# A change to a kernel

A Trainium2 kernel in raw Bass. Each change is traced through the code before it is run; then its result is given, and at the end why.

## The inputs

From the reference program:

~~~python
kernel_name = 'mk_adaln_d1_jaxref_r4_c55e5d'
_drawn_inputs = setup_inputs
def setup_inputs(seed: int=0):
    np.random.seed(seed)
    _w = jnp.asarray
    def _L0_attn_setup():
        import jax, jax.numpy as jnp
        import numpy as np
        B, T = (4, 512)
        D_MODEL = 256
        N_HEADS = 8
        HEAD_DIM = 64
        KV_LRANK = 64
        def _orthogonalize_per_head(w):
            chunks = w.reshape(N_HEADS, HEAD_DIM, D_MODEL)
            def ns(m):
                A = m @ m.T
                Bm = 1.5 * jnp.eye(HEAD_DIM, dtype=m.dtype) - 0.5 * A
                return Bm @ m
            return jax.vmap(ns)(chunks).reshape(w.shape)
        key = jax.random.key(seed)
        ks = jax.random.split(key, 6)
        def lin(k, out_dim, in_dim):
            bound = 1.0 / np.sqrt(in_dim)
            return jax.random.uniform(k, (out_dim, in_dim), jnp.float32, -bound, bound)
        Wq = _orthogonalize_per_head(lin(ks[0], N_HEADS * HEAD_DIM, D_MODEL))
        return {'x': jax.random.normal(ks[1], (B, T, D_MODEL), jnp.float32), 'Wq': Wq, 'Wkv_down': lin(ks[2], KV_LRANK, D_MODEL), 'Wk_up': lin(ks[3], N_HEADS * HEAD_DIM, KV_LRANK), 'Wv_up': lin(ks[4], N_HEADS * HEAD_DIM, KV_LRANK), 'Wo': lin(ks[5], D_MODEL, N_HEADS * HEAD_DIM)}
    _L0_attn_in = _L0_attn_setup()
    def _L0_ffn_setup():
        import jax, jax.numpy as jnp
        import numpy as np
        R = 64
        key = jax.random.key(seed)
        k1, k2, k3 = jax.random.split(key, 3)
        B, S, D_IN, D_OUT = (8, 1024, 256, 256)
        x = jax.random.normal(k1, (B, S, D_IN), dtype=jnp.float32)
        weight = jax.random.normal(k2, (D_OUT, D_IN), dtype=jnp.float32) * (1.0 / np.sqrt(D_IN))
        disha = jax.random.normal(k3, (R, D_OUT), dtype=jnp.float32) * 0.01
        return {'x': x, 'weight': weight, 'disha': disha}
    _L0_ffn_in = _L0_ffn_setup()
    _L0_c = _w((lambda *s: np.random.randn(*s).astype(np.float32) * 0.05)(16, 256))
    _L0_wmod = _w((lambda *s: np.random.randn(*s).astype(np.float32) * 0.05)(256, 6 * 256) * 256 ** (-0.5))
    _d = {'L0_attn_x': _L0_attn_in['x'], 'L0_attn_Wq': _L0_attn_in['Wq'], 'L0_attn_Wkv_down': _L0_attn_in['Wkv_down'], 'L0_attn_Wk_up': _L0_attn_in['Wk_up'], 'L0_attn_Wv_up': _L0_attn_in['Wv_up'], 'L0_attn_Wo': _L0_attn_in['Wo'], 'L0_ffn_weight': _L0_ffn_in['weight'], 'L0_ffn_disha': _L0_ffn_in['disha'], 'L0_c': _L0_c, 'L0_wmod': _L0_wmod}
    _x0 = _d['L0_attn_x']
    _d['L0_attn_x'] = jax.random.normal(jax.random.fold_in(jax.random.key(seed), 1), (16, 1024, 256), dtype=_x0.dtype)
    del _x0
    return _d
def setup_inputs(seed=0):
    import zlib
    import numpy as np
    out = dict(_drawn_inputs(seed))
    spreads = {}
    factors = {'L0_attn_Wq': 8.0,
     'L0_attn_Wkv_down': 8.0,
     'L0_attn_Wk_up': 8.0,
     'L0_attn_Wv_up': 8.0,
     'L0_attn_Wo': 8.0,
     'L0_ffn_weight': 5.997,
     'L0_ffn_disha': 37.496}
    for name, (base, spread) in spreads.items():
        noise = np.random.default_rng([zlib.crc32(name.encode()), seed]).standard_normal(out[name].shape)
        drawn = base * np.exp(spread * noise) if base else spread * noise
        out[name] = jnp.asarray(drawn.astype(out[name].dtype))
    for name, factor in factors.items():
        out[name] = (out[name] * factor).astype(out[name].dtype)
    return out
~~~

## The kernel

This version passes the check below. Parts that the changes do not touch are left out, as marked.

~~~python
from contextlib import ExitStack
import concourse.bass as bass
from concourse import mybir
P = 128
ALU = mybir.AluOpType
ACT = mybir.ActivationFunctionType
AX_X = mybir.AxisListType.X
F32 = mybir.dt.float32
F32R = mybir.dt.float32r
B, T, D = 16, 1024, 256
H, HD, R = 8, 64, 64
PAIRS = H // 2
HALF = T // 2
NT = T // P
NF = D // P
STEPS = H * NT
SCALE = float(HD) ** -0.5
EPS = 1e-5
GATE_FLOOR = 0.25
CHUNKS = 4
CT = NT // CHUNKS
RING = 4
ADDS = NT - 1
GROUPS = STEPS // NT
CUTS = 4
CUT = HALF // CUTS
MIX_LAG = CUTS
MIXED = 2
MAX_LAG = 48
STATS_STEPS = (2, 2, 3, 3, 4, 5, 6, 7)
APPLY_STEPS = (5, 8)
GATE_STEPS = ((1, 11), (3, 14), (7, 15))
PLAN = {
    "query": (34, 44, 54, 60, STEPS, STEPS + 2, STEPS + 4, STEPS + 6),
    "norm_t": (8, 10, 12, 14),
    "latent": (20, 22),
    "values_t": (30, 58),
    "mixed_hi": (12, 20, 34, 44),
    "mixed_lo": (13, 21, 35, 45),
    "out_proj": (16, 18, 24, 28, 38, 40, 48, 50),
    "norm2_t": (26, 36, 46, 56),
    "h2_split": (27, 37, 47, 57),
    "ffn": (32, 42, 52, 62),
}
def step_of(kind, i):
    if kind in PLAN:
        return PLAN[kind][i]
    return {
        "max_row": STEPS - 4 + NT * i,
        "denominator": NT * (i + 1) + 3,
    }[kind]
LAST = {
# ... lines 53 to 55 left out
    "norm2_t": (10, 13, 16, 18),
# ... lines 57 to 59 left out
BANK_A = {"norm_t": (2 * NF, 1), "values_t": (2, 1), "max_row": (GROUPS, 1), "denominator": (GROUPS, 0), "norm2_t": (CHUNKS, -1)}
BANK_B = {"latent": (2, 1), "query": (2 * PAIRS, 1), "out_proj": (NT, -1), "ffn": (CHUNKS, -1)}
class Count:
    def __init__(self, i, per, base):
        self.i, self.per, self.base = i, per, base
    def __add__(self, k):
        if isinstance(k, Count):
            return Count(self.i, self.per + k.per, self.base + k.base)
        return Count(self.i, self.per, self.base + k)
    def __sub__(self, k):
        return self + -k
    def __mul__(self, k):
        return Count(self.i, self.per * k, self.base * k)
    __radd__, __rmul__ = __add__, __mul__
    def value(self):
        return self.i * self.per + self.base
def value(n):
    return n.value() if isinstance(n, Count) else n
class Slot:
    def __init__(self, c, par, has_n=True, has_c=True, has_o=True):
        self.c, self.n, self.o = c, c + 1, c - 1
        self.par = par
        self.has_n, self.has_c, self.has_o = has_n, has_c, has_o
        self.lists = [self._pieces(x) for x in (BANK_A, BANK_B)]
    def _batch(self, which):
        return {1: (self.n, self.has_n), 0: (self.c, self.has_c), -1: (self.o, self.has_o)}[which]
    def step(self, kind, i):
        if kind in LAST and not self.has_c:
            return LAST[kind][i]
        return step_of(kind, i)
    def _pieces(self, bank):
        found = []
        for rank, (kind, (count, which)) in enumerate(bank.items()):
            for i in range(count):
                s = self.step(kind, i)
                w = which
                if s >= STEPS:
                    s, w = s - STEPS, which - 1
                batch, there = self._batch(w)
                if there:
                    found.append((s, rank, kind, i, w))
        return sorted(found)
    def at(self, s):
        return [(kind, i, bank, self._batch(w)[0], w) for bank, pieces in enumerate(self.lists)
                for (t, _, kind, i, w) in pieces if t == s]
    def before(self, bank):
        if isinstance(self.c, int):
            return sum(len(flagged(c).lists[bank]) for c in range(-1, self.c))
        return (self.c - 1) * len(self.lists[bank]) + flagged(1).before(bank)
    def through(self, bank, kind, i):
        names = [(k, j) for (_, _, k, j, _) in self.lists[bank]]
        return self.before(bank) + names.index((kind, i))
    def max_bank(self, m, ps_max, ps_scores):
        return ps_scores if not self.has_c and self.has_n and m % 2 else ps_max
    def max_item(self, s):
        if s >= MAX_LAG:
            return (self.n, s - MAX_LAG) if self.has_n else None
        return (self.c, STEPS - MAX_LAG + s) if self.has_c else None
def flagged(c):
    return Slot(c, c % 2, has_n=c + 1 < B, has_c=0 <= c < B, has_o=c > 0)
def first(z):
    return isinstance(z.n, int) and z.n == 0
def run_slots(eng, body):
    body(flagged(-1))
    body(flagged(0))
    with eng.Fori(0, (B - 2) // 2) as i:
        for u in range(2):
            body(Slot(Count(i, 2, 1 + u), (1 + u) % 2))
    body(flagged(B - 1))
    body(flagged(B))
def need(eng, sem, count):
    if isinstance(count, Count):
        assert count.base > 0, "a wait inside the loop is against zero at first"
    if isinstance(count, Count) or count > 0:
        eng.wait_ge(sem, value(count))
def need_alone(eng, sem, count):
    need(eng, sem, count)
    eng.nop(nofuse=True)
def adaln_block(nc, x, wq, wkv_down, wk_up, wv_up, wo, weight, disha, c, wmod, out):
    gates_dram = nc.dram_tensor("gates_scratch", [B, 2 * D], F32, kind="Internal").ap()
    with ExitStack() as ctx:
        def sb(name, shape, dt=F32):
            return ctx.enter_context(nc.sbuf_tensor(name, shape, dt))
        def psum(name, shape):
            return ctx.enter_context(nc.psum_tensor(name, shape, F32))
        def sem(name):
            return ctx.enter_context(nc.semaphore(name))
# ... lines 147 to 159 left out
        w_ffn = sb("w_ffn", [P, NF, D])
        mod_cols = sb("mod_cols", [P, B, 8])
        w_out_gated = sb("w_out_gated", [P, PAIRS, D])
        w_out_hi = sb("w_out_hi", [P, PAIRS, D], F32R)
        w_out_lo = sb("w_out_lo", [P, PAIRS, D], F32R)
        w_ffn_hi = sb("w_ffn_hi", [P, NF, D], F32R)
        w_ffn_lo = sb("w_ffn_lo", [P, NF, D], F32R)
        mod1 = sb("mod1", [P, 4])
        mod2 = sb("mod2", [P, 4])
        x_in = sb("x_in", [P, NT, D])
        stats1 = sb("stats1", [P, NT, 6])
        moments1 = sb("moments1", [P, NT, 2])
        rstd1 = sb("rstd1", [P, 3, NT])
# ... lines 173 to 179 left out
        query = sb("query", [P, H, T], F32R)
# ... lines 181 to 188 left out
        mixed_hi = sb("mixed_hi", [P, PAIRS, CT * P], F32R)
        mixed_lo = sb("mixed_lo", [P, PAIRS, CT * P], F32R)
        x_mid = [sb(f"x_mid{i}", [P, CT, D]) for i in range(CHUNKS)]
# ... lines 192 to 195 left out
        h2_t = sb("h2_t", [P, NF, CT * P])
        h2_hi = sb("h2_hi", [P, NF, CT * P], F32R)
        h2_lo = sb("h2_lo", [P, NF, CT * P], F32R)
        gates = h2_t[:, :, :]
        w_ffn_gated = x_norm2[:, :, :]
# ... lines 201 to 214 left out
        s_gate = [m[0:B, :, :] for m in x_mid]
        def mixed_parts(z, i):
            if not z.has_c and i % 2:
                return [query_m[:, j, :].rearrange("p (k n) -> p k n", k=PAIRS) for j in range(2)]
            return mixed_hi[:, :, :], mixed_lo[:, :, :]
        def group_queries(g):
            p, half = divmod(g, 2)
            return query[:, 2 * p:2 * p + 2, half * HALF:(half + 1) * HALF]
        def normed2(z, g):
            if not z.has_c and g % 2:
                return values[0][:, :, :].rearrange("p k n -> p (k n)").rearrange("p (j d) -> p j d", j=CT)
            return x_norm2[:, :, :]
# ... lines 227 to 238 left out
        gate_steps = sem("gate_steps")
        x_loaded = sem("x_loaded")
        x_mid_loaded = [sem(f"x_mid_loaded{i}") for i in range(CHUNKS)]
        gates_loaded = sem("gates_loaded")
# ... lines 243 to 245 left out
        out_stored = [sem(f"out_stored{i}") for i in range(CHUNKS)]
# ... lines 247 to 250 left out
        full = [sem("a_full"), sem("b_full")]
        a_full, b_full = full
        a_drained = sem("a_drained")
        b_drained = sem("b_drained")
# ... lines 255 to 258 left out
        w_out_hi_done = sem("w_out_hi_done")
        w_out_split = sem("w_out_split")
        mixed_hi_done = sem("mixed_hi_done")
        mixed_split = sem("mixed_split")
        w_ffn_hi_done = sem("w_ffn_hi_done")
        w_ffn_split = sem("w_ffn_split")
        h2_hi_done = sem("h2_hi_done")
        h2_split = sem("h2_split")
# ... lines 267 to 272 left out
        stats1_steps = sem("stats1_steps")
        rstd1_steps = sem("rstd1_steps")
        x_normed = sem("x_normed")
        mod1_set = sem("mod1_set")
        mod2_set = sem("mod2_set")
        gated = sem("gated")
# ... lines 279 to 283 left out
        def _(sp):
# ... lines 285 to 292 left out
            sp.dma_start(x_in[:, :, :], x_v[0]).then_inc(x_loaded, 16)
# ... lines 294 to 299 left out
            def slot(z):
                for s in range(STEPS):
                    if s == 0 and z.has_n:
                        if not first(z):
                            need_alone(sp, a_full, z.before(0))
                            sp.dma_start(x_in[:, :, :], x_v[value(z.n)]).then_inc(x_loaded, 16)
                        else:
                            sp.wait_ge(gate_steps, 3 + CHUNKS)
                            for g in range(CHUNKS):
                                j, cols = g // 2, slice(g % 2 * P, (g % 2 + 1) * P)
                                sp.dma_start(gates_dram[:, g * P:(g + 1) * P], s_gate[g][:, j, cols]).then_inc(out_stored[g], 16)
                            for g in range(CHUNKS):
                                sp.wait_ge(out_stored[g], 16)
                    if s == 1 and z.has_o:
                        need_alone(sp, b_drained, z.before(1))
                        sp.dma_start(gates[:, :, :].rearrange("p k d -> p (k d)"),
                                     gates_dram[bass.ds(value(z.o), 1), :].partition_broadcast(P)).then_inc(gates_loaded, 16)
                        for g in range(CHUNKS):
                            need_alone(sp, out_stored[g], 16 * (z.o + 1))
                            sp.dma_start(x_mid[g][:, :, :], x_v[value(z.o)][:, g * CT:(g + 1) * CT, :]).then_inc(x_mid_loaded[g], 16)
                    if z.has_n and s == step_of("latent", 1) + 2:
                        need_alone(sp, b_drained, z.through(1, "latent", 1) + 1)
                        sp.dma_start(key_lo[1 - z.par][P - 1:P, :].bitcast(F32), ones_row[:, :].bitcast(F32)).then_inc(key_row_set, 16)
                    for j in range(GROUPS):
                        copy, row = STEPS + NT * (j - 1) + 1, step_of("max_row", j) + 1
                        late = row >= STEPS
                        b, there = (z.c, z.has_c) if late else (z.n, z.has_n)
                        if s == copy % STEPS and there:
                            need_alone(sp, scores_ready, 2 * NT * (GROUPS * b + j - 1))
                            if j == 0:
                                need_alone(sp, b_drained, z.through(1, "query", 1) + 1)
                            elif j in (4, 6):
                                need_alone(sp, b_drained, z.through(1, "query", j + 1) + 1)
                            elif j == 2:
                                need_alone(sp, b_drained, z.before(1))
                            sp.dma_start(query_m[:, j % 2, :].rearrange("p (h n) -> p h n", h=2).bitcast(F32),
                                         group_queries(j).bitcast(F32)).then_inc(query_m_copied, 16)
                        if s == row % STEPS and there:
                            need_alone(sp, a_drained, z.through(0, "max_row", j) + 1)
                            need_alone(sp, query_m_copied, 16 * (GROUPS * b + j + 1))
                            need_alone(sp, max_row_set, 16 * (GROUPS * b + j))
                            sp.dma_start(query_m[P - 1:P, j % 2, :].bitcast(F32),
                                         max_row[j % 2][:, :].bitcast(F32)).then_inc(max_row_set, 16)
                    for g in range(CHUNKS):
                        if z.has_o and s == z.step("ffn", g) + 1:
                            need_alone(sp, b_drained, z.through(1, "ffn", g) + 1)
                            sp.dma_start(out_v[value(z.o)][:, g * CT:(g + 1) * CT, :], x_mid[g][:, :, :]).then_inc(out_stored[g], 16)
            run_slots(sp, slot)
            for g in range(CHUNKS):
                sp.wait_ge(out_stored[g], 16 * (B + 1))
        @block.tensor
        def _(pe):
# ... lines 352 to 396 left out
            def project(side, rows, cols):
                products = [(w, h, f) for f in range(NF) for w, h in ((w_in_hi, h_hi), (w_in_hi, h_lo), (w_in_lo, h_hi))]
                for j, (w, h, f) in enumerate(products):
                    last = nc.tensor.matmul(side[:, :], w[:, f, rows], h[:, f, cols],
                                            start=(j == 0), stop=(j == len(products) - 1))
                return last
            def mix(z, s):
                g, k = divmod(s, NT)
                par = z.par
                if k == 0:
                    need(pe, group_mixed, GROUPS * z.c + g - 1)
                for j in range(2):
                    last = nc.tensor.matmul(ps_mix[g % 2][j * R:j * R + R, :], values[par][:, k, :],
                                     probs[:, s % RING, j * HALF:(j + 1) * HALF],
                                     start=(k == 0), stop=(k == NT - 1))
                if k == NT - 1:
                    last.then_inc(group_done, 1)
            def scores(z, s):
                g, k = divmod(s, NT)
                if z.has_c:
                    if k == 0:
                        need(pe, max_row_set, 16 * (GROUPS * z.c + g + 1))
                    if s == 0:
                        need(pe, key_row_set, 16 * (z.c + 1))
                        if isinstance(z.c, int) and z.c == 0:
                            pe.wait_ge(maxima_done, STEPS - MAX_LAG)
                    for j in range(2):
                        need(pe, exps_done, 2 * (STEPS * z.c + s) - 1 + j)
# ... lines 425 to 448 left out
            def side_work(z, s, denominators):
                for kind, i, bank, b, w in z.at(s):
# ... lines 451 to 454 left out
                    if kind == "norm_t":
                        half, f = divmod(i, NF)
                        t0 = half * NT // 2
                        if f == 0:
                            need(pe, x_normed, NT * b + t0 + NT // 2)
# ... lines 460 to 490 left out
                    elif kind == "out_proj":
                        if i == 0:
                            need(pe, w_out_split, b + 1)
# ... lines 494 to 521 left out
            def mixes(z, s):
                if s == 1 and z.has_o:
                    if not z.has_c:
                        need(pe, exps_done, 2 * STEPS * z.c)
                    zo = Slot(z.o, 1 - z.par)
                    for t in range(STEPS - MIXED, STEPS):
                        mix(zo, t)
                if s > 1 and z.has_c and s % MIXED == 1:
                    if s == MIXED + 1:
                        need(pe, a_drained, values_drained(z))
                    for t in range(s - MIXED - 1, s - 1):
                        mix(z, t)
            def slot(z):
                for s in range(STEPS):
                    scores(z, s)
                    maximum(z, s)
                    if s % MIXED == 1:
                        mixes(z, s)
                        side_work(z, s, denominators=True)
                    side_work(z, s, denominators=False)
            def values_drained(z):
                before = flagged(z.c - 1) if isinstance(z.c, int) else Slot(z.c - 1, 1 - z.par)
                if not isinstance(z.c, int):
                    names = [(kind, i) for (_, _, kind, i, _) in before.lists[0]]
                    return z.before(0) - (len(names) - names.index(("values_t", 1)) - 1)
                return before.through(0, "values_t", 1) + 1
            run_slots(pe, slot)
        @block.scalar
        def _(act):
            act.wait_ge(c_loaded, 32)
            nc.scalar.activation(s_silu[:, 0, :, :], s_c, ACT.Exp, scale=-1.0).then_inc(exp_c_made, 1)
            def split_h2(z, g):
                need(act, a_drained, z.through(0, "norm2_t", g) + 1)
                need(act, b_full, z.through(1, "ffn", g - 1) + 1 if g else z.before(1))
                nc.scalar.activation(h2_hi[:, :, :], h2_t[:, :, :], ACT.Copy).then_inc(h2_hi_done, 1)
            act.wait_ge(fold_a_kept, 8)
            nc.scalar.activation(w_in_hi[:, :, :], s_w_in, ACT.Copy).then_inc(w_hi_done, 1)
            def slot(z):
                for s in range(STEPS):
# ... lines 561 to 568 left out
                    if s == GATE_STEPS[1][z.has_c] and z.has_o:
                        need(act, gated, 2 * (z.o + 1))
                        nc.scalar.activation(w_out_hi[:, :, :], w_out_gated[:, :, :], ACT.Copy).then_inc(w_out_hi_done, 1)
                        nc.scalar.activation(w_ffn_hi[:, :, :], w_ffn_gated, ACT.Copy).then_inc(w_ffn_hi_done, 1)
                    for g in range(CHUNKS):
# ... lines 574 to 631 left out
        def _(pool):
# ... lines 633 to 639 left out
            def inverse_root(moments, rstd, steps, count):
                nc.gpsimd.tensor_scalar(rstd[:, 0, :], moments[:, :, 1], EPS, None, ALU.add).then_inc(steps, 1)
                nc.gpsimd.tensor_scalar(rstd[:, 2, :], moments[:, :, 0], -1.0, None, ALU.mult).then_inc(steps, 1)
                need(pool, steps, count + 2)
                n = rstd.shape[2]
                nc.gpsimd.tensor_tensor(out=rstd[:, 1, :], in0=rstd[:, 0, :], in1=minus_half[:, 0:n], op=ALU.pow).then_inc(steps, 1)
                need_alone(pool, steps, count + 3)
            def add_probs(z, s):
                g, k = divmod(s, NT)
                if k == 0:
                    return
                done = ADDS * (GROUPS * z.c + g) + k - 1
                total = prob_sum[g % 2]
                need(pool, exps_done, 2 * (STEPS * z.c + s + 1))
                if k > 1:
                    need(pool, adds_done, done)
                before = probs[:, (s - 1) % RING, :] if k == 1 else total[:, :]
                nc.gpsimd.tensor_tensor(out=total[:, :], in0=before, in1=probs[:, s % RING, :], op=ALU.add).then_inc(adds_done, 1)
            def slot(z):
                for s in range(STEPS):
                    if s == 0 and z.has_o:
                        add_probs(Slot(z.o, 1 - z.par), STEPS - 1)
                    if s > 0 and z.has_c:
                        add_probs(z, s - 1)
                    if s == 0:
                        if z.has_o:
                            need(pool, a_drained, z.before(0))
                            nc.gpsimd.tensor_copy(mod2[:, :], mod_cols[:, bass.ds(value(z.o), 1), 4:8].rearrange("p b k -> p (b k)")).then_inc(mod2_set, 1)
                    if s in APPLY_STEPS and z.has_n:
                        half = APPLY_STEPS.index(s)
                        tiles = slice(half * NT // 2, (half + 1) * NT // 2)
                        need_alone(pool, stats1_steps, 2 * NT * z.n + NT * (half + 1))
                        inverse_root(moments1[:, tiles, :], rstd1[:, :, tiles], rstd1_steps, 3 * (2 * z.n + half))
                        for t in range(NT)[tiles]:
                            nc.gpsimd.tensor_scalar(x_in[:, t, :], x_in[:, t, :], rstd1[:, 2, t:t + 1], rstd1[:, 1, t:t + 1],
                                                    ALU.add, ALU.mult).then_inc(x_normed, 1)
                    if s == APPLY_STEPS[-1] and z.has_n:
                        need(pool, a_drained, z.before(0))
                        if first(z):
                            pool.wait_ge(fold_b_kept, 10)
                        nc.gpsimd.tensor_copy(mod1[:, :], mod_cols[:, bass.ds(value(z.n), 1), 0:4].rearrange("p b k -> p (b k)")).then_inc(mod1_set, 1)
                    if s == GATE_STEPS[0][z.has_c] and z.has_o:
                        need(pool, gates_loaded, 16 * (z.o + 1))
                        need(pool, b_full, z.before(1))
                        nc.gpsimd.tensor_tensor(out=w_out_gated[:, :, :], in0=w_out[:, :, :],
                                                in1=gates[:, 0:1, :].broadcast_to([P, PAIRS, D]), op=ALU.mult).then_inc(gated, 1)
                        nc.gpsimd.tensor_tensor(out=w_ffn_gated[:, :, :], in0=w_ffn[:, :, :],
                                                in1=gates[:, 1:2, :].broadcast_to([P, NF, D]), op=ALU.mult).then_inc(gated, 1)
                    for g in range(CHUNKS):
                        if z.has_o and s == z.step("out_proj", CT * g + CT - 1) + 2:
                            need_alone(pool, stats2_steps, 2 * (NT * z.o + CT * (g + 1)))
                            inverse_root(moments2[g % 2], rstd2[g % 2], rstd2_steps, 3 * (CHUNKS * z.o + g))
                            for j in range(CT):
                                nc.gpsimd.tensor_scalar(normed2(z, g)[:, j, :], x_mid[g][:, j, :], rstd2[g % 2][:, 2, j:j + 1],
                                                        rstd2[g % 2][:, 1, j:j + 1], ALU.add, ALU.mult).then_inc(x_normed2, 1)
            run_slots(pool, slot)
        @block.vector
        def _(dve):
            def statistics(n, t):
                if t == 0:
                    need(dve, x_loaded, 16 * (n + 1))
                nc.vector.bn_stats(stats1[:, t, :], x_in[:, t, :]).then_inc(stats1_steps, 1)
                need_alone(dve, stats1_steps, 2 * (NT * n + t) + 1)
                nc.vector.bn_aggr(moments1[:, t, :], stats1[:, t, :]).then_inc(stats1_steps, 1)
            dve.wait_ge(exp_c_made, 1)
            nc.vector.tensor_scalar(s_silu[:, 1, :, :], s_silu[:, 0, :, :], 1.0, None, ALU.add).then_inc(silu_steps, 1)
            dve.wait_ge(silu_steps, 1)
            nc.vector.reciprocal(s_silu[:, 0, :, :], s_silu[:, 1, :, :]).then_inc(silu_steps, 1)
            dve.wait_ge(silu_steps, 2)
            nc.vector.tensor_tensor(s_silu[:, 2, :, :], s_silu[:, 0, :, :], s_c, ALU.mult).then_inc(silu_steps, 1)
            for t in range(NT):
                statistics(0, t)
# ... lines 712 to 750 left out
            def divide(z, s):
                for lag in range(1, MIX_LAG + 1):
                    for kind, i, bank, b, w in z.at(s - lag):
                        if kind != "denominator":
                            continue
                        if lag == 1:
                            need(dve, a_drained, z.through(bank, kind, i) + 1)
                        cols = slice((lag - 1) * CUT, lag * CUT)
                        nc.vector.reciprocal(recip[:, cols], prob_total[:, cols]).then_inc(recips_done, 1)
                        if lag < MIX_LAG:
                            continue
                        need(dve, recips_done, CUTS * (GROUPS * b + i + 1))
                        need(dve, group_done, GROUPS * b + i + 1)
                        mpar = z.par if w == 0 else 1 - z.par
                        p, half = divmod(i, 2)
                        nc.vector.tensor_tensor(mixed[mpar][:, p, half * HALF:(half + 1) * HALF], ps_mix[i % 2][:, :],
                                                recip[:, :], ALU.mult).then_inc(group_mixed, 1)
            dve.wait_ge(w_hi_done, 1)
            nc.vector.tensor_tensor(w_in_lo[:, :, :], s_w_in, w_in_hi[:, :, :].bitcast(F32), ALU.subtract).then_inc(w_split, 1)
            def slot(z):
                for s in range(STEPS):
                    item = z.max_item(s)
                    if item:
                        b, m = item
                        need(dve, max_scores_ready, STEPS * b + m + 1)
                        nc.vector.tensor_reduce(neg_max[:, m:m + 1], z.max_bank(m, ps_max, ps_scores)[:, :], AX_X, ALU.max, negate=True).then_inc(maxima_done, 1)
                    divide(z, s)
                    if s == GATE_STEPS[2][z.has_c] and z.has_o:
                        need(dve, w_out_hi_done, z.o + 1)
                        nc.vector.tensor_tensor(w_out_lo[:, :, :], w_out_gated[:, :, :], w_out_hi[:, :, :].bitcast(F32),
                                                ALU.subtract).then_inc(w_out_split, 1)
                        need(dve, w_ffn_hi_done, z.o + 1)
                        nc.vector.tensor_tensor(w_ffn_lo[:, :, :], w_ffn_gated, w_ffn_hi[:, :, :].bitcast(F32),
                                                ALU.subtract).then_inc(w_ffn_split, 1)
                    for g in range(CHUNKS):
                        if z.has_o and s == z.step("mixed_lo", g):
                            need(dve, mixed_hi_done, CHUNKS * z.o + g + 1)
                            hi, lo = mixed_parts(z, g)
                            nc.vector.tensor_tensor(lo, mixed[1 - z.par][:, :, g * CT * P:(g + 1) * CT * P],
                                                    hi.bitcast(F32), ALU.subtract).then_inc(mixed_split, 1)
                    for kind, i, bank, b, w in z.at(s - 1):
                        if kind == "norm_t":
# ... lines 793 to 796 left out
                            nc.vector.tensor_tensor(h_lo[:, f, cols], h_whole[:, i % 2, :], h_hi[:, f, cols].bitcast(F32),
                                                    ALU.subtract).then_inc(h_split, 1)
                    for t in range(NT):
                        if z.has_n and not first(z) and s == STATS_STEPS[t]:
                            statistics(z.n, t)
# ... lines 802 to 837 left out
_INS = ['L0_attn_x', 'L0_attn_Wq', 'L0_attn_Wkv_down', 'L0_attn_Wk_up', 'L0_attn_Wv_up', 'L0_attn_Wo',
        'L0_ffn_weight', 'L0_ffn_disha', 'L0_c', 'L0_wmod']
_OUTS = [((B, T, D), 'float32')]
def kernel(**inputs):
# ... lines 842 to 847 left out
    for name in _INS:
        a = _np.ascontiguousarray(inputs[name])
        arrays[f"in_{name}_dram"] = a
        args.append(nc.dram_tensor(f"in_{name}_dram", a.shape, _mybir.dt.from_np(a.dtype), kind="ExternalInput").ap())
    for i, (shape, dtype) in enumerate(_OUTS):
        dt = _mybir.dt.from_np(_np.dtype(dtype))
        args.append(nc.dram_tensor(f"out_{i}_dram", shape, dt, kind="ExternalOutput").ap())
# ... lines 855 to 859 left out
~~~

## The check

Each version is built for the chip and then run in the instruction-level simulator with its race detector on. The run must end, and the outputs must be finite and agree with the reference within bounds. A version can fail by a data race, a semaphore race, a deadlock, NaN or inf, wrong values, a read of memory that it has not written, or a refusal by the build. The simulator fills memory that was never written with NaN and refuses most reads of bytes that still belong to an earlier tile.

## Change 1, to the kernel above

~~~diff
--- before.py
+++ after.py
@@ -27,20 +27,23 @@
 MIX_LAG = CUTS
 MIXED = 2
 MAX_LAG = 48
-STATS_STEPS = (2, 2, 3, 3, 4, 5, 6, 7)
-APPLY_STEPS = (5, 8)
-GATE_STEPS = ((1, 11), (3, 14), (7, 15))
+AHEAD_LOAD, AHEAD_STATS, AHEAD_APPLY = 44, (48, 49, 50, 51), 53
+NEXT_LOAD, NEXT_STATS, NEXT_APPLY = 61, (0, 1, 2, 3), 4
+HALVES = (tuple(range(NT // 2, NT)), tuple(range(NT // 2)))
+OUT_GATES_LOAD, OUT_GATE, OUT_HI, OUT_LO = 44, 52, 54, (56, 59)
+FFN_GATE, FFN_HI, FFN_LO = (1, 8), (3, 9), (7, 11)
 PLAN = {
-    "query": (34, 44, 54, 60, STEPS, STEPS + 2, STEPS + 4, STEPS + 6),
-    "norm_t": (8, 10, 12, 14),
-    "latent": (20, 22),
-    "values_t": (30, 58),
-    "mixed_hi": (12, 20, 34, 44),
-    "mixed_lo": (13, 21, 35, 45),
-    "out_proj": (16, 18, 24, 28, 38, 40, 48, 50),
-    "norm2_t": (26, 36, 46, 56),
-    "h2_split": (27, 37, 47, 57),
-    "ffn": (32, 42, 52, 62),
+    "query": (40, 42, 50, 58, STEPS, STEPS + 2, STEPS + 4, STEPS + 6),
+    "norm_t": (8, 10, 16, 18),
+    "latent": (26, 32),
+    "values_t": (54, 60),
+    "mixed_hi": (8, 16, 24, 40),
+    "mixed_lo": (9, 17, 25, 41),
+    "out_proj": (12, 14, 20, 22, 30, 36, 44, 46),
+    "norm2": (16, 25, 38, 49),
+    "norm2_t": (24, 34, 48, 56),
+    "h2_split": (25, 35, 49, 57),
+    "ffn": (28, 38, 52, 62),
 }
 def step_of(kind, i):
     if kind in PLAN:
@@ -53,33 +56,18 @@
     "mixed_hi": (8, 8, 9, 10),
     "mixed_lo": (8, 8, 10, 11),
     "out_proj": (8, 8, 9, 9, 11, 11, 14, 14),
+    "norm2": (10, 11, 13, 16),
     "norm2_t": (10, 13, 16, 18),
     "h2_split": (11, 14, 16, 18),
     "ffn": (12, 15, 17, 19),
 }
 BANK_A = {"norm_t": (2 * NF, 1), "values_t": (2, 1), "max_row": (GROUPS, 1), "denominator": (GROUPS, 0), "norm2_t": (CHUNKS, -1)}
 BANK_B = {"latent": (2, 1), "query": (2 * PAIRS, 1), "out_proj": (NT, -1), "ffn": (CHUNKS, -1)}
-class Count:
-    def __init__(self, i, per, base):
-        self.i, self.per, self.base = i, per, base
-    def __add__(self, k):
-        if isinstance(k, Count):
-            return Count(self.i, self.per + k.per, self.base + k.base)
-        return Count(self.i, self.per, self.base + k)
-    def __sub__(self, k):
-        return self + -k
-    def __mul__(self, k):
-        return Count(self.i, self.per * k, self.base * k)
-    __radd__, __rmul__ = __add__, __mul__
-    def value(self):
-        return self.i * self.per + self.base
-def value(n):
-    return n.value() if isinstance(n, Count) else n
 class Slot:
-    def __init__(self, c, par, has_n=True, has_c=True, has_o=True):
+    def __init__(self, c, par, has_nn=True, has_n=True, has_c=True, has_o=True):
         self.c, self.n, self.o = c, c + 1, c - 1
         self.par = par
-        self.has_n, self.has_c, self.has_o = has_n, has_c, has_o
+        self.has_nn, self.has_n, self.has_c, self.has_o = has_nn, has_n, has_c, has_o
         self.lists = [self._pieces(x) for x in (BANK_A, BANK_B)]
     def _batch(self, which):
         return {1: (self.n, self.has_n), 0: (self.c, self.has_c), -1: (self.o, self.has_o)}[which]
@@ -103,9 +91,7 @@
         return [(kind, i, bank, self._batch(w)[0], w) for bank, pieces in enumerate(self.lists)
                 for (t, _, kind, i, w) in pieces if t == s]
     def before(self, bank):
-        if isinstance(self.c, int):
-            return sum(len(flagged(c).lists[bank]) for c in range(-1, self.c))
-        return (self.c - 1) * len(self.lists[bank]) + flagged(1).before(bank)
+        return sum(len(flagged(c).lists[bank]) for c in range(-1, self.c))
     def through(self, bank, kind, i):
         names = [(k, j) for (_, _, k, j, _) in self.lists[bank]]
         return self.before(bank) + names.index((kind, i))
@@ -116,22 +102,15 @@
             return (self.n, s - MAX_LAG) if self.has_n else None
         return (self.c, STEPS - MAX_LAG + s) if self.has_c else None
 def flagged(c):
-    return Slot(c, c % 2, has_n=c + 1 < B, has_c=0 <= c < B, has_o=c > 0)
+    return Slot(c, c % 2, has_nn=c + 2 < B, has_n=c + 1 < B, has_c=0 <= c < B, has_o=c > 0)
 def first(z):
-    return isinstance(z.n, int) and z.n == 0
+    return z.n == 0
 def run_slots(eng, body):
-    body(flagged(-1))
-    body(flagged(0))
-    with eng.Fori(0, (B - 2) // 2) as i:
-        for u in range(2):
-            body(Slot(Count(i, 2, 1 + u), (1 + u) % 2))
-    body(flagged(B - 1))
-    body(flagged(B))
+    for c in range(-1, B + 1):
+        body(flagged(c))
 def need(eng, sem, count):
-    if isinstance(count, Count):
-        assert count.base > 0, "a wait inside the loop is against zero at first"
-    if isinstance(count, Count) or count > 0:
-        eng.wait_ge(sem, value(count))
+    if count > 0:
+        eng.wait_ge(sem, count)
 def need_alone(eng, sem, count):
     need(eng, sem, count)
     eng.nop(nofuse=True)
@@ -193,10 +172,10 @@
         moments2 = [sb(f"moments2_{i}", [P, CT, 2]) for i in range(2)]
         rstd2 = [sb(f"rstd2_{i}", [P, 3, CT]) for i in range(2)]
         x_norm2 = sb("x_norm2", [P, CT, D])
+        gates = sb("gates", [P, 2, D])
         h2_t = sb("h2_t", [P, NF, CT * P])
         h2_hi = sb("h2_hi", [P, NF, CT * P], F32R)
         h2_lo = sb("h2_lo", [P, NF, CT * P], F32R)
-        gates = h2_t[:, :, :]
         w_ffn_gated = x_norm2[:, :, :]
         stage = [m[:, :, :].rearrange("p a t -> p (a t)") for m in mixed]
         s_wmod = stage[0][:, 0:3072].rearrange("p (k n) -> p k n", k=NF)
@@ -275,7 +254,8 @@
         x_normed = sem("x_normed")
         mod1_set = sem("mod1_set")
         mod2_set = sem("mod2_set")
-        gated = sem("gated")
+        out_gated = sem("out_gated")
+        ffn_gated = sem("ffn_gated")
         stats2_steps = sem("stats2_steps")
         rstd2_steps = sem("rstd2_steps")
         x_normed2 = sem("x_normed2")
@@ -290,7 +270,8 @@
             sp.dma_start(s_wkv, wkv_down).then_inc(qk_loaded, 16)
             sp.dma_start(s_wo, wo.rearrange("(k p) n -> p k n", p=P)).then_inc(qk_loaded, 16)
             x_v = x.rearrange("b (t p) d -> b p t d", p=P)
-            sp.dma_start(x_in[:, :, :], x_v[0]).then_inc(x_loaded, 16)
+            for tiles in HALVES:
+                sp.dma_start(x_in[:, tiles[0]:tiles[-1] + 1, :], x_v[0][:, tiles[0]:tiles[-1] + 1, :]).then_inc(x_loaded, 16)
             sp.dma_start(s_wmod, wmod.rearrange("(k p) n -> p k n", p=P)).then_inc(wmod_loaded, 16)
             sp.dma_start(s_wv, wv_up.rearrange("(k p) n -> p k n", p=P)).then_inc(out_weights_loaded, 16)
             sp.dma_start(s_weight, weight.rearrange("(k p) n -> p k n", p=P)).then_inc(out_weights_loaded, 16)
@@ -299,24 +280,27 @@
             out_v = out.rearrange("b (t p) d -> b p t d", p=P)
             def slot(z):
                 for s in range(STEPS):
-                    if s == 0 and z.has_n:
-                        if not first(z):
-                            need_alone(sp, a_full, z.before(0))
-                            sp.dma_start(x_in[:, :, :], x_v[value(z.n)]).then_inc(x_loaded, 16)
-                        else:
-                            sp.wait_ge(gate_steps, 3 + CHUNKS)
-                            for g in range(CHUNKS):
-                                j, cols = g // 2, slice(g % 2 * P, (g % 2 + 1) * P)
-                                sp.dma_start(gates_dram[:, g * P:(g + 1) * P], s_gate[g][:, j, cols]).then_inc(out_stored[g], 16)
-                            for g in range(CHUNKS):
-                                sp.wait_ge(out_stored[g], 16)
+                    if s == 0 and first(z):
+                        sp.wait_ge(gate_steps, 3 + CHUNKS)
+                        for g in range(CHUNKS):
+                            j, cols = g // 2, slice(g % 2 * P, (g % 2 + 1) * P)
+                            sp.dma_start(gates_dram[:, g * P:(g + 1) * P], s_gate[g][:, j, cols]).then_inc(out_stored[g], 16)
+                        for g in range(CHUNKS):
+                            sp.wait_ge(out_stored[g], 16)
+                    if s == AHEAD_LOAD and z.has_nn:
+                        need_alone(sp, a_full, z.through(0, "norm_t", 3) + 1)
+                        sp.dma_start(x_in[:, NT // 2:, :], x_v[z.n + 1][:, NT // 2:, :]).then_inc(x_loaded, 16)
+                    if s == NEXT_LOAD and z.has_nn:
+                        need_alone(sp, a_full, z.through(0, "values_t", 1) + 1)
+                        sp.dma_start(x_in[:, 0:NT // 2, :], x_v[z.n + 1][:, 0:NT // 2, :]).then_inc(x_loaded, 16)
+                    if s == OUT_GATES_LOAD and z.has_c:
+                        need_alone(sp, ffn_gated, z.c)
+                        sp.dma_start(gates[:, :, :].rearrange("p k d -> p (k d)"),
+                                     gates_dram[z.c:z.c + 1, :].partition_broadcast(P)).then_inc(gates_loaded, 16)
                     if s == 1 and z.has_o:
-                        need_alone(sp, b_drained, z.before(1))
-                        sp.dma_start(gates[:, :, :].rearrange("p k d -> p (k d)"),
-                                     gates_dram[bass.ds(value(z.o), 1), :].partition_broadcast(P)).then_inc(gates_loaded, 16)
                         for g in range(CHUNKS):
                             need_alone(sp, out_stored[g], 16 * (z.o + 1))
-                            sp.dma_start(x_mid[g][:, :, :], x_v[value(z.o)][:, g * CT:(g + 1) * CT, :]).then_inc(x_mid_loaded[g], 16)
+                            sp.dma_start(x_mid[g][:, :, :], x_v[z.o][:, g * CT:(g + 1) * CT, :]).then_inc(x_mid_loaded[g], 16)
                     if z.has_n and s == step_of("latent", 1) + 2:
                         need_alone(sp, b_drained, z.through(1, "latent", 1) + 1)
                         sp.dma_start(key_lo[1 - z.par][P - 1:P, :].bitcast(F32), ones_row[:, :].bitcast(F32)).then_inc(key_row_set, 16)
@@ -343,7 +327,7 @@
                     for g in range(CHUNKS):
                         if z.has_o and s == z.step("ffn", g) + 1:
                             need_alone(sp, b_drained, z.through(1, "ffn", g) + 1)
-                            sp.dma_start(out_v[value(z.o)][:, g * CT:(g + 1) * CT, :], x_mid[g][:, :, :]).then_inc(out_stored[g], 16)
+                            sp.dma_start(out_v[z.o][:, g * CT:(g + 1) * CT, :], x_mid[g][:, :, :]).then_inc(out_stored[g], 16)
             run_slots(sp, slot)
             for g in range(CHUNKS):
                 sp.wait_ge(out_stored[g], 16 * (B + 1))
@@ -418,7 +402,7 @@
                         need(pe, max_row_set, 16 * (GROUPS * z.c + g + 1))
                     if s == 0:
                         need(pe, key_row_set, 16 * (z.c + 1))
-                        if isinstance(z.c, int) and z.c == 0:
+                        if z.c == 0:
                             pe.wait_ge(maxima_done, STEPS - MAX_LAG)
                     for j in range(2):
                         need(pe, exps_done, 2 * (STEPS * z.c + s) - 1 + j)
@@ -456,7 +440,7 @@
                         half, f = divmod(i, NF)
                         t0 = half * NT // 2
                         if f == 0:
-                            need(pe, x_normed, NT * b + t0 + NT // 2)
+                            need(pe, x_normed, NT * (b + 1))
                         need(pe, a_drained, count)
                         for t in range(4):
                             last = nc.tensor.transpose(side[:, t * P:(t + 1) * P],
@@ -490,7 +474,7 @@
                                                     prob_sum[i % 2][:, j * HALF:(j + 1) * HALF], start=True, stop=True)
                     elif kind == "out_proj":
                         if i == 0:
-                            need(pe, w_out_split, b + 1)
+                            need(pe, w_out_split, len(OUT_LO) * (b + 1))
                         g, j = divmod(i, CT)
                         need(pe, mixed_split, CHUNKS * b + g + 1)
                         need(pe, b_drained, count)
@@ -540,11 +524,7 @@
                         side_work(z, s, denominators=True)
                     side_work(z, s, denominators=False)
             def values_drained(z):
-                before = flagged(z.c - 1) if isinstance(z.c, int) else Slot(z.c - 1, 1 - z.par)
-                if not isinstance(z.c, int):
-                    names = [(kind, i) for (_, _, kind, i, _) in before.lists[0]]
-                    return z.before(0) - (len(names) - names.index(("values_t", 1)) - 1)
-                return before.through(0, "values_t", 1) + 1
+                return flagged(z.c - 1).through(0, "values_t", 1) + 1
             run_slots(pe, slot)
         @block.scalar
         def _(act):
@@ -566,10 +546,12 @@
                             need(act, scores_ready, 2 * (STEPS * z.c + s) + half + 1)
                             nc.scalar.activation(probs[:, s % RING, half * HALF:(half + 1) * HALF], ps_score[half],
                                                  ACT.Exp, scale=SCALE).then_inc(exps_done, 1)
-                    if s == GATE_STEPS[1][z.has_c] and z.has_o:
-                        need(act, gated, 2 * (z.o + 1))
+                    if s == FFN_HI[z.has_c] and z.has_o:
+                        need(act, ffn_gated, z.o + 1)
+                        nc.scalar.activation(w_ffn_hi[:, :, :], w_ffn_gated, ACT.Copy).then_inc(w_ffn_hi_done, 1)
+                    if s == OUT_HI and z.has_c:
+                        need(act, out_gated, z.c + 1)
                         nc.scalar.activation(w_out_hi[:, :, :], w_out_gated[:, :, :], ACT.Copy).then_inc(w_out_hi_done, 1)
-                        nc.scalar.activation(w_ffn_hi[:, :, :], w_ffn_gated, ACT.Copy).then_inc(w_ffn_hi_done, 1)
                     for g in range(CHUNKS):
                         if z.has_o and z.has_c and s == z.step("h2_split", g):
                             split_h2(z, g)
@@ -644,6 +626,14 @@
                 n = rstd.shape[2]
                 nc.gpsimd.tensor_tensor(out=rstd[:, 1, :], in0=rstd[:, 0, :], in1=minus_half[:, 0:n], op=ALU.pow).then_inc(steps, 1)
                 need_alone(pool, steps, count + 3)
+            def apply(n, part):
+                tiles = HALVES[part]
+                cols = slice(tiles[0], tiles[-1] + 1)
+                need_alone(pool, stats1_steps, 2 * NT * n + NT * (part + 1))
+                inverse_root(moments1[:, cols, :], rstd1[:, :, cols], rstd1_steps, 3 * (2 * n + part))
+                for t in tiles:
+                    nc.gpsimd.tensor_scalar(x_in[:, t, :], x_in[:, t, :], rstd1[:, 2, t:t + 1], rstd1[:, 1, t:t + 1],
+                                            ALU.add, ALU.mult).then_inc(x_normed, 1)
             def add_probs(z, s):
                 g, k = divmod(s, NT)
                 if k == 0:
@@ -664,29 +654,33 @@
                     if s == 0:
                         if z.has_o:
                             need(pool, a_drained, z.before(0))
-                            nc.gpsimd.tensor_copy(mod2[:, :], mod_cols[:, bass.ds(value(z.o), 1), 4:8].rearrange("p b k -> p (b k)")).then_inc(mod2_set, 1)
-                    if s in APPLY_STEPS and z.has_n:
-                        half = APPLY_STEPS.index(s)
-                        tiles = slice(half * NT // 2, (half + 1) * NT // 2)
-                        need_alone(pool, stats1_steps, 2 * NT * z.n + NT * (half + 1))
-                        inverse_root(moments1[:, tiles, :], rstd1[:, :, tiles], rstd1_steps, 3 * (2 * z.n + half))
-                        for t in range(NT)[tiles]:
-                            nc.gpsimd.tensor_scalar(x_in[:, t, :], x_in[:, t, :], rstd1[:, 2, t:t + 1], rstd1[:, 1, t:t + 1],
-                                                    ALU.add, ALU.mult).then_inc(x_normed, 1)
-                    if s == APPLY_STEPS[-1] and z.has_n:
+                            nc.gpsimd.tensor_copy(mod2[:, :], mod_cols[:, z.o:z.o + 1, 4:8].rearrange("p b k -> p (b k)")).then_inc(mod2_set, 1)
+                    if s == NEXT_APPLY and z.has_n:
+                        if first(z):
+                            apply(0, 0)
+                        apply(z.n, 1)
                         need(pool, a_drained, z.before(0))
                         if first(z):
                             pool.wait_ge(fold_b_kept, 10)
-                        nc.gpsimd.tensor_copy(mod1[:, :], mod_cols[:, bass.ds(value(z.n), 1), 0:4].rearrange("p b k -> p (b k)")).then_inc(mod1_set, 1)
-                    if s == GATE_STEPS[0][z.has_c] and z.has_o:
+                        nc.gpsimd.tensor_copy(mod1[:, :], mod_cols[:, z.n:z.n + 1, 0:4].rearrange("p b k -> p (b k)")).then_inc(mod1_set, 1)
+                    if s == AHEAD_APPLY and z.has_nn:
+                        apply(z.n + 1, 0)
+                    if s == FFN_GATE[z.has_c] and z.has_o:
                         need(pool, gates_loaded, 16 * (z.o + 1))
                         need(pool, b_full, z.before(1))
+                        nc.gpsimd.tensor_tensor(out=w_ffn_gated[:, :, :], in0=w_ffn[:, :, :],
+                                                in1=gates[:, 1:2, :].broadcast_to([P, NF, D]), op=ALU.mult).then_inc(ffn_gated, 1)
+                    if s == OUT_GATE and z.has_c:
+                        need(pool, gates_loaded, 16 * (z.c + 1))
+                        if z.has_o:
+                            need(pool, b_full, z.through(1, "out_proj", NT - 1) + 1)
                         nc.gpsimd.tensor_tensor(out=w_out_gated[:, :, :], in0=w_out[:, :, :],
-                                                in1=gates[:, 0:1, :].broadcast_to([P, PAIRS, D]), op=ALU.mult).then_inc(gated, 1)
-                        nc.gpsimd.tensor_tensor(out=w_ffn_gated[:, :, :], in0=w_ffn[:, :, :],
-                                                in1=gates[:, 1:2, :].broadcast_to([P, NF, D]), op=ALU.mult).then_inc(gated, 1)
+                                                in1=gates[:, 0:1, :].broadcast_to([P, PAIRS, D]), op=ALU.mult).then_inc(out_gated, 1)
                     for g in range(CHUNKS):
-                        if z.has_o and s == z.step("out_proj", CT * g + CT - 1) + 2:
+                        if z.has_o and s == z.step("norm2", g):
+                            old = g - 1 if z.has_c else g - 2
+                            if old >= 0:
+                                need_alone(pool, a_full, z.through(0, "norm2_t", old) + 1)
                             need_alone(pool, stats2_steps, 2 * (NT * z.o + CT * (g + 1)))
                             inverse_root(moments2[g % 2], rstd2[g % 2], rstd2_steps, 3 * (CHUNKS * z.o + g))
                             for j in range(CT):
@@ -695,11 +689,12 @@
             run_slots(pool, slot)
         @block.vector
         def _(dve):
-            def statistics(n, t):
-                if t == 0:
-                    need(dve, x_loaded, 16 * (n + 1))
+            def statistics(n, part, i):
+                t = HALVES[part][i]
+                if i == 0:
+                    need(dve, x_loaded, 32 * n + 16 * (part + 1))
                 nc.vector.bn_stats(stats1[:, t, :], x_in[:, t, :]).then_inc(stats1_steps, 1)
-                need_alone(dve, stats1_steps, 2 * (NT * n + t) + 1)
+                need_alone(dve, stats1_steps, 2 * (NT * n + NT // 2 * part + i) + 1)
                 nc.vector.bn_aggr(moments1[:, t, :], stats1[:, t, :]).then_inc(stats1_steps, 1)
             dve.wait_ge(exp_c_made, 1)
             nc.vector.tensor_scalar(s_silu[:, 1, :, :], s_silu[:, 0, :, :], 1.0, None, ALU.add).then_inc(silu_steps, 1)
@@ -707,8 +702,9 @@
             nc.vector.reciprocal(s_silu[:, 0, :, :], s_silu[:, 1, :, :]).then_inc(silu_steps, 1)
             dve.wait_ge(silu_steps, 2)
             nc.vector.tensor_tensor(s_silu[:, 2, :, :], s_silu[:, 0, :, :], s_c, ALU.mult).then_inc(silu_steps, 1)
-            for t in range(NT):
-                statistics(0, t)
+            for part in range(2):
+                for i in range(NT // 2):
+                    statistics(0, part, i)
             dve.wait_ge(fold_a, 1)
             fold_out = [ps_score[0], ps_score[1], ps_mix[0], ps_mix[1]]
             for f in range(NF):
@@ -775,13 +771,15 @@
                         need(dve, max_scores_ready, STEPS * b + m + 1)
                         nc.vector.tensor_reduce(neg_max[:, m:m + 1], z.max_bank(m, ps_max, ps_scores)[:, :], AX_X, ALU.max, negate=True).then_inc(maxima_done, 1)
                     divide(z, s)
-                    if s == GATE_STEPS[2][z.has_c] and z.has_o:
-                        need(dve, w_out_hi_done, z.o + 1)
-                        nc.vector.tensor_tensor(w_out_lo[:, :, :], w_out_gated[:, :, :], w_out_hi[:, :, :].bitcast(F32),
-                                                ALU.subtract).then_inc(w_out_split, 1)
+                    if s == FFN_LO[z.has_c] and z.has_o:
                         need(dve, w_ffn_hi_done, z.o + 1)
                         nc.vector.tensor_tensor(w_ffn_lo[:, :, :], w_ffn_gated, w_ffn_hi[:, :, :].bitcast(F32),
                                                 ALU.subtract).then_inc(w_ffn_split, 1)
+                    if s in OUT_LO and z.has_c:
+                        need(dve, w_out_hi_done, z.c + 1)
+                        pairs = slice(2 * OUT_LO.index(s), 2 * OUT_LO.index(s) + 2)
+                        nc.vector.tensor_tensor(w_out_lo[:, pairs, :], w_out_gated[:, pairs, :], w_out_hi[:, pairs, :].bitcast(F32),
+                                                ALU.subtract).then_inc(w_out_split, 1)
                     for g in range(CHUNKS):
                         if z.has_o and s == z.step("mixed_lo", g):
                             need(dve, mixed_hi_done, CHUNKS * z.o + g + 1)
@@ -796,9 +794,10 @@
                             cols = slice(half * HALF, (half + 1) * HALF)
                             nc.vector.tensor_tensor(h_lo[:, f, cols], h_whole[:, i % 2, :], h_hi[:, f, cols].bitcast(F32),
                                                     ALU.subtract).then_inc(h_split, 1)
-                    for t in range(NT):
-                        if z.has_n and not first(z) and s == STATS_STEPS[t]:
-                            statistics(z.n, t)
+                    if z.has_n and not first(z) and s in NEXT_STATS:
+                        statistics(z.n, 1, NEXT_STATS.index(s))
+                    if z.has_nn and s in AHEAD_STATS:
+                        statistics(z.n + 1, 0, AHEAD_STATS.index(s))
                     for g in range(CHUNKS):
                         if z.has_o and s == z.step("h2_split", g):
                             need(dve, h2_hi_done, CHUNKS * z.o + g + 1)
~~~

### Trace

1. Hunks in order.
 - Constants: `HALVES` is (tiles 4..7, tiles 0..3). New load, stats, apply and gate steps, a new `PLAN`, and a "norm2" row in `PLAN` and `LAST`.
 - `Count` and `value` go; `Slot` gains `has_nn`; `run_slots` is unrolled over c = -1..16.
 - `gates` becomes its own [P, 2, D] buffer (2 KiB per partition) instead of an alias of `h2_t`.
 - `gated` is split into `out_gated` and `ffn_gated`.
 - SP: two starting loads of x on `x_loaded`; per-slot loads at s = 44 and s = 61; the gate load at s = 44 for batch c.
 - PE: norm_t waits `NT * (b + 1)`; out_proj waits `2 * (b + 1)` on `w_out_split`; `values_drained` is simplified.
 - ACT, Pool, DVE: the output weights are gated one slot early, the FFN weights at the start of the slot; Pool has `apply`; norm2 has an explicit `a_full` wait; DVE statistics go by part.

2. Unrolling. c runs through -1, 0, 1..14, 15, 16, the same slots as before. `before` sums over integers and the printed uses index with `z.n`, `z.o`, `z.c`. For c = 14, `has_nn` is 16 < 16, false, so no batch 16 is loaded. For c = -1 it is true and batch 1 is loaded ahead. Whether the omitted lines still use `value` is not visible.

3. Counts of the statistics. Batch 0: part 0 gives `2 * (0 + 0 + i) + 1` = 1, 3, 5, 7; part 1 gives 9..15. Batch 1 part 0 runs in slot -1 at steps 48..51 with 17..23, and part 1 in slot 0 at steps 0..3 with 25..31. `apply(1, 0)` waits 16 + 8 = 24, and `apply(1, 1)` waits 32. The producer, DVE, issues parts in that order. The root counts 3 * (2n + part) are 0, 3, 6, 9. These agree.

4. Does the load ahead overwrite tiles still in use? `need_alone(sp, a_full, z.through(0, "norm_t", 3) + 1)` at s = 44 follows norm_t 3 (step 18), the last transpose of tiles 4..7. Pool's normalising writes precede it through `x_normed` at `NT * (b + 1)`. `moments1` and `rstd1` of these tiles follow the same chain. Tiles 0..3 wait for values_t 1 at step 60, later than their norm_t reads. This closes at those two waits.

5. Starting loads and `x_loaded`. The new lines are

 `for tiles in HALVES: sp.dma_start(x_in[:, tiles[0]:tiles[-1] + 1, :], ...).then_inc(x_loaded, 16)`

 Trip 1 moves tiles 4..7, trip 2 moves tiles 0..3. No SP wait stands between them, so both are in flight together on one semaphore. The reader is `need(dve, x_loaded, 32 * n + 16 * (part + 1))`: for n = 0, part 0 this is `x_loaded >= 16`, followed by `bn_stats(stats1[:, 4, :], x_in[:, 4, :])`.

 Which increments can make 16? Each DMA contributes up to sixteen separate +1s. 10 from the first and 6 from the second also reach 16, as do all 16 from the second. The Trainium skill's page on DMA says that completion is not FIFO per issuing engine, and that two DMAs in flight sharing one semaphore let such a wait pass before the first has fully landed.

 Does anything earlier on DVE order it? Before it DVE waits `exp_c_made` and `silu_steps`, which come from `c` and not from x. Nothing closes it: the wait at 16 can be met by different increments, and tile 4 is then read while its load may be unfinished. The old code had one load and one wait of 16.

 Other semaphores with several DMAs in flight differ: `c_loaded` is awaited at 32, and `x_mid_loaded` and `out_stored` have one semaphore per chunk.

6. Does the same arise in steady state? In slot c the load at s = 44 precedes the one at s = 61 on SP. The second waits for `a_full` through values_t 1 at step 60. DVE waits for the first load at step 48, and PE's work up to step 60 waits on drains and maxima made later by DVE. That plausibly orders the first load's completion before the second's issue, though part of the chain is in omitted lines. The fault at the start does not need it.

7. Gates buffer. The load of batch c at s = 44 waits `ffn_gated >= z.c`. The c-th increment comes from `FFN_GATE` in slot c, reading row 1 of batch c-1; the row 0 read came earlier on Pool, in slot c-1 at step 52. One load is in flight at a time: the gating op at step 52 waits `16 * (z.c + 1)`, and the following load waits for a later `ffn_gated`. `gates_dram` is written before, since SP waits all four `out_stored` at 16. Closed.

8. Output weights. Pool writes `w_out_gated` at step 52 after `b_full` through out_proj 7 (step 46). Its old readers, ACT's hi and DVE's lo, finished before out_proj 0, which waits `w_out_split >= 2 * (b + 1)`. ACT waits `out_gated >= c + 1`; DVE waits `w_out_hi_done >= c + 1` and increments at 56 and 59, two pairs each, so pairs 0..3 are covered. In slot 16 the weights come from slot 15. Closed by the out_proj wait.

9. `w_ffn_gated` shares bytes with `x_norm2`. Can norm2 0 (step 16) overwrite it before DVE's lo at step 11? Pool waits `stats2_steps`, which DVE must raise for out_proj 0 and 1 (steps 12, 14), after its own step 11. That step waited `w_ffn_hi_done`, so ACT has read too. The order holds if, as the plan implies, these statistics sit past step 11; the lines are partly left out. Chunks g > 0 wait `norm2_t` of `g - 1` full: steps 24, 34, 48 before 25, 38, 49. In slot 16 chunks alternate buffers, hence `g - 2`. No cycle appears.

10. SP blocking. At s = 61 SP waits for values_t 1 from step 60 before placing max row 0, which PE needs at the next slot's step 0. The wait needs only earlier PE work, so it resolves. The 2 KiB growth cannot be set against a total, since many allocations are omitted.

11. Weighing. The first fault met is the pair of starting loads on `x_loaded` with a wait at half their sum. It is present on every run, at the first statistics of DVE, and nothing in the printed lines orders the two increments. A checker of semaphores should report a wait that different increments can meet; a data race on `x_in` tiles 4..7 is the same fault seen through memory. The rest closes or rests on omitted lines. The forecast is a semaphore race. What remains for a pass is a simulator that treats two loads on one queue as completing in order.

Verdict before the run: it fails with a semaphore race (chance of passing: 17 in 100).

### Result

The version failed with a semaphore race.

~~~text
SemaphoreRace: DVE (I-30578) waits for semaphore $113 x_loaded >= 16, which can be met by SP (I-58) (incremented it to 16) and also by SP (I-59) (incremented it to 32): on hardware the wait may pass after either.
~~~

## Trying a fix

Step 5 of the trace found this fault. I-58 and I-59 are its two starting loads of `x_in`, both counted on `x_loaded`; I-30578 is DVE's wait at 16 for batch 0, part 0. One semaphore per half cures it, and also frees the loads of step 6 from omitted lines.

~~~diff
--- before.py
+++ after.py
@@ -217,5 +217,5 @@
         fold_b_kept = sem("fold_b_kept")
         gate_steps = sem("gate_steps")
-        x_loaded = sem("x_loaded")
+        x_loaded = [sem(f"x_loaded{i}") for i in range(2)]
         x_mid_loaded = [sem(f"x_mid_loaded{i}") for i in range(CHUNKS)]
         gates_loaded = sem("gates_loaded")
@@ -271,6 +271,6 @@
             sp.dma_start(s_wo, wo.rearrange("(k p) n -> p k n", p=P)).then_inc(qk_loaded, 16)
             x_v = x.rearrange("b (t p) d -> b p t d", p=P)
-            for tiles in HALVES:
-                sp.dma_start(x_in[:, tiles[0]:tiles[-1] + 1, :], x_v[0][:, tiles[0]:tiles[-1] + 1, :]).then_inc(x_loaded, 16)
+            for part, tiles in enumerate(HALVES):
+                sp.dma_start(x_in[:, tiles[0]:tiles[-1] + 1, :], x_v[0][:, tiles[0]:tiles[-1] + 1, :]).then_inc(x_loaded[part], 16)
             sp.dma_start(s_wmod, wmod.rearrange("(k p) n -> p k n", p=P)).then_inc(wmod_loaded, 16)
             sp.dma_start(s_wv, wv_up.rearrange("(k p) n -> p k n", p=P)).then_inc(out_weights_loaded, 16)
@@ -290,8 +290,8 @@
                     if s == AHEAD_LOAD and z.has_nn:
                         need_alone(sp, a_full, z.through(0, "norm_t", 3) + 1)
-                        sp.dma_start(x_in[:, NT // 2:, :], x_v[z.n + 1][:, NT // 2:, :]).then_inc(x_loaded, 16)
+                        sp.dma_start(x_in[:, NT // 2:, :], x_v[z.n + 1][:, NT // 2:, :]).then_inc(x_loaded[0], 16)
                     if s == NEXT_LOAD and z.has_nn:
                         need_alone(sp, a_full, z.through(0, "values_t", 1) + 1)
-                        sp.dma_start(x_in[:, 0:NT // 2, :], x_v[z.n + 1][:, 0:NT // 2, :]).then_inc(x_loaded, 16)
+                        sp.dma_start(x_in[:, 0:NT // 2, :], x_v[z.n + 1][:, 0:NT // 2, :]).then_inc(x_loaded[1], 16)
                     if s == OUT_GATES_LOAD and z.has_c:
                         need_alone(sp, ffn_gated, z.c)
@@ -693,5 +693,5 @@
                 t = HALVES[part][i]
                 if i == 0:
-                    need(dve, x_loaded, 32 * n + 16 * (part + 1))
+                    need(dve, x_loaded[part], 16 * (n + 1))
                 nc.vector.bn_stats(stats1[:, t, :], x_in[:, t, :]).then_inc(stats1_steps, 1)
                 need_alone(dve, stats1_steps, 2 * (NT * n + NT // 2 * part + i) + 1)
~~~

Each half's semaphore rises by 16 per batch, so batch n waits at `16 * (n + 1)`. Its next load follows `norm_t` 3, hence `x_normed`, the statistics and that very wait, so its increment comes after it. The patch adds one semaphore and no buffer. An omitted use of `x_loaded` would break the build, which is unlikely. The larger risk is a second race in the rescheduled, partly omitted lines, hidden until now. Chance of passing: 74 in 100.

The patched version passed the check.

The run confirms that one semaphore per half ends the reported race with values within bounds; the patched version was not run on a chip. The patch cures the fault, adds no wait and gives up no overlap between the loads. The four changed lines that use `x_loaded` were tested only together. The try says that the patch frees the loads of step 6 from omitted lines, which is only partly so. The two halves of one batch no longer need to be ordered against each other for the count. That a half's next load comes after DVE's wait and after the last reads of its tiles still rests on `a_full`, whose increments sit in omitted PE lines.

## Why change 1 failed

The Trainium skill's DMA page decides the case: completion is not FIFO per issuing engine, so with two DMAs in flight on one semaphore, a wait below their sum does not say whose data has landed. Before the change these lines were protected because one load filled `x_in` and the wait of `16 * (n + 1)` was its full count. A chip would be exposed too, by the same rule; the chip harm is not run.

The trace in hindsight. The forecast before the run was right, and step 5 decided it. In step 9, DVE is said to raise `stats2_steps` "for out_proj 0 and 1 (steps 12, 14), after its own step 11"; this holds for slots with a current batch, but in slot 16 `out_proj` 0 and 1 are at 8, 8 and `FFN_LO` is at 7, so the numbers differ while the order stays. Step 9 also leaned on left-out statistics lines, and step 6 on left-out chain lines, as both said. The result settles neither. The patched version reported no fault in the steady-state loads, now on separate semaphores.

To carry over. When a change splits one DMA into several that are in flight together, do not wait on their shared semaphore for less than the combined total, since a partial count does not say which DMA landed. Give each DMA its own semaphore, wait for the combined total, or order the later DMA's increment after the wait or after the increments that the wait counts.
